# A change to a kernel

A Trainium2 kernel in raw Bass. Each change is traced through the code before it is run; then its result is given, and at the end why.

## The inputs

From the reference program:

~~~python
kernel_name = 'mk_recurrent_d1_jaxref_r4_b4a310'
~~~

The reference program's inputs, by name, type and shape:

~~~text
L0_attn_x: float32 [8, 512, 512]
L0_attn_Wq: float32 [512, 512]
L0_attn_Wk: float32 [512, 512]
L0_attn_Wv: float32 [512, 512]
L0_attn_Wo: float32 [512, 512]
L0_ffn_w_fc: float32 [2048, 512]
L0_ffn_w_proj: float32 [512, 2048]
~~~

## The kernel

This version passes the check below. Parts that the changes do not touch are left out, as marked.

~~~python
from contextlib import ExitStack
import concourse.bass as bass
from concourse import mybir
F32 = mybir.dt.float32
F16 = mybir.dt.float16
BF16 = mybir.dt.bfloat16
ALU = mybir.AluOpType
ACT = mybir.ActivationFunctionType
AX_X = mybir.AxisListType.X
P = 128
NB, S, D = 8, 512, 512
H, DK = 16, 32
NF = DK // 2
F = 4 * D
NT = S // P
ND = D // P
FC = F // P
HS = P // NF
GH = P // DK
NG = H // GH
KS = 3 * DK
SPLITS = 3
KM = KS + SPLITS
INV_GROW = 4096.0
# ... lines 25 to 30 stand in the diff
ROUNDS += [r for h in range(0, H, 4) for r in ((0, h, 4), (1, h, 2), (1, h + 2, 2))]
NR = len(ROUNDS)
SHORT = [r for r in range(NR) if ROUNDS[r][0] == 0]
LONG = [r for r in range(NR) if ROUNDS[r][0] > 0]
SUM_LAG = 2
UP_BANKS = (1, 0, 2)
# ... lines 37 to 42 left out
NSQ = len(SQ_SLOTS)
# ... lines 44 to 47 left out
N_ABS = 8
# ... lines 49 to 56 left out
LAST_BANKS = (3, 4, 5, 0)
DOWN_PER_HEAD = 4
DOWN_BEFORE_MAXIMA = DOWN_BESIDE_SCORES + 8
X_BANKS = (3, 4, 5, 2)
def program(nc, x, w_q, w_k, w_v, w_o, w_fc, w_proj, rope_cos, rope_sin, out, norm_row):
    with ExitStack() as ctx:
        def sb(name, shape, dt):
            return ctx.enter_context(nc.sbuf_tensor(name, shape, dt))
        def sem(name):
            return ctx.enter_context(nc.semaphore(name))
        qkT = sb("qkT", [P, 2, 2, ND, 2, 2, P], F16)
        voT = sb("voT", [P, 2, 2, ND, D], F16)
        fcT = sb("fcT", [P, ND, F], F16)
        projT = sb("projT", [P, FC, D], F16)
# ... lines 71 to 78 left out
        xr_buf = sb("xr_buf", [P, NT, D], F32)
        x_sb = xr_buf[:]
        rope_sum = xr_buf[:].rearrange("p (a b) t -> p a b t", a=2)
        xh_buf = sb("xh_buf", [P, NT, D], F32)
        xhat = xh_buf[:]
        xT = sb("xT", [P, 2, ND, S], F16)
# ... lines 85 to 104 left out
        v_sb = sb("v_sb", [P, NT, D], F32)
        ctxT = sb("ctxT", [P, 2, NG, S], F16)
        gate = sb("gate", [P, NT, D], F32)
        resid = sb("resid", [P, 2, D], F32)
        w_rowsum = sb("w_rowsum", [P, D], F16)
        ident16 = sb("ident16", [P, P], F16)
        ident32 = sb("ident32", [P, P], F32)
        mask_q = sb("mask_q", [P, P], BF16)
        selector = sb("selector", [SPLITS * H, H, DK], F16)
        ones32 = sb("ones32", [P, 1], F32)
# ... lines 115 to 121 left out
        w_part = ffn[:].rearrange("p k t -> p (k t)")[:, 0:2 * N_ABS]
        w_all = sb("w_all", [P, 6], F32)
        scl = sb("scl", [P, 20], F32)
        raw_attn = [gate[:], ctxT[:].rearrange("p a b t -> p (a b t)").bitcast(F32).rearrange("p (a t) -> p a t", a=ND),
                    v_sb[:], xhat]
        raw_fc = stacks[:].rearrange("p a h t -> p (a h t)").bitcast(F32).rearrange("p (c d) -> p c d", c=FC)
# ... lines 128 to 135 stand in the diff
        st_region = [banks[:, 0:3, :].rearrange("p b c -> p (b c)"), banks[:, 3:6, :].rearrange("p b c -> p (b c)")]
        w_dma = [sem(f"w_dma{i}") for i in range(6)]
        tab_dma, ones_dma = sem("tab_dma"), sem("ones_dma")
        consts = sem("consts")
        w_max_ready, w_max_all = sem("w_max_ready"), sem("w_max_all")
# ... lines 141 to 149 stand in the diff
        resid_dma = [sem("resid_dma0"), sem("resid_dma1")]
        stack_dma = [sem("stack_dma0"), sem("stack_dma1")]
        bn_ready, mv_ready, ln_step = sem("bn_ready"), sem("mv_ready"), sem("ln_step")
        xhat_ready, row_dma, rows_dma = sem("xhat_ready"), sem("row_dma"), sem("rows_dma")
        xT_ps, xhi_ready, xlo_ready = sem("xT_ps"), sem("xhi_ready"), sem("xlo_ready")
        rope_row_ready = sem("rope_row_ready")
        qk_ps, rope_prod_ready, rope_sum_ready = sem("qk_ps"), sem("rope_prod_ready"), sem("rope_sum_ready")
# ... lines 157 to 168 left out
        selector_step = sem("selector_step")
        maxT_ps, maxT_ready = sem("maxT_ps"), sem("maxT_ready")
        sums_read, ffn_step, var_ready, rstd_ready = sem("sums_read"), sem("ffn_step"), sem("var_ready"), sem("rstd_ready")
        ln_ready = sem("ln_ready")
        centred, tanh_ready, gate_ready = sem("centred"), sem("tanh_ready"), sem("gate_ready")
        st_ps, probs_ready, probs_masked, pv_ps = sem("st_ps"), sem("probs_ready"), sem("probs_masked"), sem("pv_ps")
# ... lines 175 to 181 stand in the diff
        n_first = len(units)
        units += [("fc", o) for o in range(0, FC, 2)]
        units += [("proj", o, f) for o in (0, 2, 1, 3) for f in range(0, 4, 2)]
        n_tern = len(units) - n_first
        units += [("attn", 3, o) for o in range(ND)]
        n_units = len(units)
# ... lines 188 to 207 stand in the diff
            return raw_proj[:, unit[1], unit[2] * 512:(unit[2] + 2) * 512]
        block = ctx.enter_context(nc.Block())
        @block.sync
        def _(sp):
            def load_weight(raw, w, n):
                sp.dma_start(raw, w.rearrange("(c p) d -> p c d", p=P)).then_inc(w_dma[n], 16)
# ... lines 214 to 238 left out
            def body(b, first=False, last=False):
# ... lines 240 to 245 left out
                for pair in range(4):
# ... lines 247 to 249 left out
                    if pair % 2 == 0 and first:
                        sp.wait_ge(w_unit_ready, n_first + FC // 4 * (1 + pair // 2))
# ... lines 252 to 256 left out
                    for third, part in enumerate(order):
                        for half in range(2):
                            row = third * DK + half * NF
                            sp.dma_start(stack[row:row + NF, heads, :], split_buf[:, pair % 2, 2 * part + half, :]
# ... lines 261 to 285 left out
            sp.wait_ge(out_dma, NB * NT * 16)
        @block.tensor
        def _(pe):
            pe.wait_ge(consts, 1)
            def turn_weights(first, end):
# ... lines 291 to 300 stand in the diff
                    mm.then_inc(w_turned, 1)
            def spread_largest(k, m, bank):
                pe.wait_ge(w_max_ready, k + 1)
# ... lines 304 to 310 stand in the diff
                for f in range(FC):
                    mm = pe.matmul(banks[:, 7, :], ones16[:], projT[:, f, :], start=(f == 0), stop=(f == FC - 1))
                mm.then_inc(rowsum_ps, 1)
            def three_products(out_ap, hi_lo, n, key):
                for c in range(n):
                    for k, (a, r) in enumerate(((0, 0), (0, 1), (1, 0))):
                        lhs, rhs = hi_lo(a, r, c)
                        mm = pe.matmul(out_ap, lhs, rhs, start=(c == 0 and k == 0), stop=(c == n - 1 and k == 2))
                return mm
            def out_projection(b):
                for t in range(NT):
# ... lines 322 to 325 left out
                    three_products(banks[:, 6 + t % 2, :],
                                   lambda a, r, c: (ctxT[:, a, c, t * P:(t + 1) * P], voT[:, 1, r, c, :]),
                                   NG, "o").then_inc(wo_ps, 1)
            def turn_tokens(b, t, first=False):
# ... lines 330 to 334 left out
                for c in range(ND):
                    mm = pe.transpose(banks[:, X_BANKS[t], c * P:(c + 1) * P], xhat[:, t, c * P:(c + 1) * P], ident32[:])
                mm.then_inc(xT_ps, 1)
            def last_out_products(b, t, groups):
                for c in groups:
                    for k, (a, r) in enumerate(((0, 0), (0, 1), (1, 0))):
                        mm = pe.matmul(banks[:, LAST_BANKS[t], :], ctxT[:, a, c, t * P:(t + 1) * P], voT[:, 1, r, c, :],
                                       start=(c == 0 and k == 0), stop=(c == NG - 1 and k == 2))
                return mm
# ... lines 344 to 350 left out
            def body(b, first=False, last=False):
                for t in range(NT):
                    pe.wait_ge(xlo_ready, b * NT + t + 1)
                    if t == 0 and first:
                        pe.wait_ge(w_kept, ND)
# ... lines 356 to 359 left out
                    three_products(banks[:, t % 2, :],
                                   lambda a, r, c: (xT[:, a, c, t * P:(t + 1) * P], voT[:, 0, r, c, :]),
                                   ND, "v").then_inc(v_ps, 1)
# ... lines 363 to 366 left out
                for pair in range(4):
                    if pair >= 2:
                        pe.wait_ge(rope_prod_ready, b * 16 + 4 * (pair - 2) + 4)
                    if first:
                        pe.wait_ge(w_kept, ND + 2 * pair + 2)
                    for half in range(2):
                        three_products(banks[:, 2 + 2 * (pair % 2) + half, :],
                                       lambda a, r, c: (qkT[:, pair // 2, r, c, pair % 2, half, :], xT[:, a, c, :]),
# ... lines 375 to 386 stand in the diff
                    out_projection(b - 1)
                def score_round(r):
                    i, h0, n = ROUNDS[r]
                    if S_BANKS[r % NSB] in UP_BANKS and r < NSB:
                        pe.wait_ge(sq_ready, b * FC + UP_END[S_BANKS[r % NSB]])
                    if r == 0:
                        for s in stack_dma:
                            pe.wait_ge(s, (b + 1) * 192)
                        pe.wait_ge(rope_prod_ready, b * 16 + 16)
# ... lines 396 to 400 left out
                    bank = banks[:, S_BANKS[r % NSB], 0:n * keys]
# ... lines 402 to 406 left out
                    else:
                        diagonal = bank.rearrange("p (h k) -> p h k", h=n)[:, :, i * P:keys]
                        mask = mask_q[:].unsqueeze(1).broadcast_to([P, n, P])
                    pe.matmul(diagonal, ident16[:], mask, start=False, stop=True).then_inc(s_ps, 1)
                for f in range(FC):
                    if f < 2:
                        pe.wait_ge(v_ready, b * NT + 3 + f)
                    elif f < NUB:
                        pe.wait_ge(rope_prod_ready, b * 16 + 12)
# ... lines 416 to 424 stand in the diff
                                           start=(c == 0 and part == 0), stop=(c == ND - 1 and part == 1))
# ... lines 426 to 431 stand in the diff
                    for t in range(NT):
                        if t == 0:
                            if not first:
                                pe.wait_ge(scaled_ready, b * NT)
                            pe.wait_ge(sq_ready, b * FC + FC - 2)
# ... lines 437 to 443 left out
                        for f, part in order:
# ... lines 445 to 448 left out
                            if t < NT - 1:
                                pe.matmul(banks[:, 0, t:t + 1], lhs, ones16[:, 0:1], **ends)
                            mm = pe.matmul(banks[:, 6 + t % 2, :], lhs, projT[:, f, :], **ends)
                            if ends["stop"]:
                                mm.then_inc(down_ps, 1)
# ... lines 454 to 469 left out
                for i in range(NT):
                    mm = pe.transpose(banks16[0:SPLITS * H, 1, i * P:(i + 1) * P],
                                      max_parts[:, i].rearrange("p s h -> p (s h)"), ident16[:])
                mm.then_inc(maxT_ps, 1)
                for f in range(FC):
                    for part in range(2):
                        pe.matmul(banks[:, 0, NT - 1:NT], hid[:, part, f, S - P:S], ones16[:, 0:1],
                                  start=(f == 0 and part == 0), stop=(f == FC - 1 and part == 1))
                pe.wait_ge(sq_added, b * (FC - 1) + FC - 1)
                for t in range(NT):
                    mm = pe.matmul(banks[:, 0, NT + t:NT + t + 1], sq_sum[:, t * P:(t + 1) * P], ones32[:], start=True, stop=True)
                mm.then_inc(sq_ps, 1)
# ... lines 482 to 486 left out
                def scores(h):
# ... lines 488 to 496 left out
                    for j in (0, 1, 3, 2):
                        at, n = KEY_COLS[j], S - j * P
                        mm = pe.matmul(ps[:, at:at + n], k_stack[0:KM, h, j * P:(j + 1) * P], q_stack[0:KM, h, j * P:S],
                                       start=True, stop=True)
                    mm.then_inc(st_ps, 1)
                def turn_inverses():
                    pe.wait_ge(inv_split, b + 1)
                    pe.wait_ge(centred, b * NT + NT - 1)
                    for i in range(NT):
                        mm = pe.transpose(banks16[0:SPLITS * H, 6, i * P:(i + 1) * P],
                                          inv_parts[:, i].rearrange("p s h -> p (s h)"), ident16[:])
                    mm.then_inc(invT_ps, 1)
                def weigh(g, j):
# ... lines 510 to 518 left out
                    if j == 1:
                        if g == 0:
                            pe.wait_ge(centred, b * NT + NT)
                        pe.matmul(banks[:, 7, :], selector[:, GH * g:GH * (g + 1), :].rearrange("p h d -> p (h d)"), invT,
                                  start=True, stop=True).then_inc(spread_ps, 1)
                    at, n = KEY_COLS[j], S - j * P
                    for k in range(GH):
                        head = GH * g + k
                        mm = pe.matmul(banks[k * DK:(k + 1) * DK, 6, j * P:S], v_sb[:, j, head * DK:(head + 1) * DK],
                                       probs[:, g % 2, k, at:at + n], start=(j == 0), stop=(j == NT - 1),
                                       tile_position=(0, k * DK))
                    if j == NT - 1:
                        mm.then_inc(pv_ps, 1)
# ... lines 532 to 556 left out
            turn_weights(0, ND)
# ... lines 558 to 562 left out
                body(b)
            body(NB - 1, last=True)
            last_out_projection(NB - 1)
        @block.scalar
        def _(act):
            def keep_weights(u):
# ... lines 569 to 582 stand in the diff
                    if m >= 2:
                        mm = nc.scalar.copy(voT[:, m - 2, :, :, o * P:(o + 1) * P], src)
                    for part, half in [(p, h) for p in range(2) for h in range(2)] if m < 2 else []:
                        part_src = src[:, part].rearrange("p c (h f two) -> p c f h two", h=GH, two=2)[:, :, :, :, half]
                        dst = qkT[:, m, part, :, o // 2, half, :].rearrange("p c (f h) -> p c f h", h=HS)
                        mm = nc.scalar.copy(dst[:, :, :, GH * (o % 2):GH * (o % 2) + GH], part_src)
                mm.then_inc(w_kept, 1)
            def sum_magnitudes(k):
                width = F * D // P // N_ABS
                if k == 0:
                    act.wait_ge(w_dma[5], 16)
                else:
# ... lines 595 to 606 stand in the diff
                                     bias=ln[:, 7, t:t + 1]).then_inc(xhat_ready, 1)
            def split_tokens(b):
                for t in range(NT):
                    act.wait_ge(xT_ps, b * NT + t + 1)
                    nc.scalar.copy(xT[:, 0, :, t * P:(t + 1) * P],
                                   banks[:, X_BANKS[t], :].rearrange("p (c n) -> p c n", c=ND)).then_inc(xhi_ready, 1)
            for t in range(NT):
                normalise(0, t)
            for u in range(ND):
                keep_weights(u)
            split_tokens(0)
            def body(b, first=False, last=False):
                for t in range(NT):
                    act.wait_ge(v_ps, b * NT + t + 1)
                    nc.scalar.activation(v_sb[:, t, :], banks[:, t % 2, :], ACT.Copy, scale=norm_c[:, t:t + 1]).then_inc(v_ready, 1)
                    for u in TURNS_AFTER_V[t] if first else []:
# ... lines 623 to 642 stand in the diff
                            act.wait_ge(stack_dma[pair % 2], b * 192 + 96)
# ... lines 644 to 649 stand in the diff
                    if b == 1 and f == 0:
                        act.wait_ge(w_unit_ready, n_units)
                    if f > NSQ:
                        act.wait_ge(sq_added, b * (FC - 1) + f - NSQ)
                    dst = sq_sum[:] if f == 0 else squares[f % NSQ]
                    nc.scalar.activation(dst, banks[:, UP_BANKS[f % NUB], :], ACT.Square, scale=col(INV_G)).then_inc(sq_ready, 1)
                for f in range(FC):
# ... lines 657 to 671 stand in the diff
                square(FC - 1)
                if first:
                    act.wait_ge(rowsum_ps, 1)
                    nc.scalar.copy(w_rowsum[:], banks[:, 7, :]).then_inc(rowsum_kept, 1)
                for r, (i, h0, n) in enumerate(ROUNDS):
                    keys = (i + 1) * P
                    if r in SHORT:
                        act.wait_ge(shifted, b * len(SHORT) + SHORT.index(r) + 1)
                        block = banks[:, S_BANKS[r % NSB], 0:n * keys]
                        nc.scalar.activation(block, block, ACT.Exp, scale=col(EXP_SCALE)).then_inc(short_exp, 1)
                    else:
# ... lines 683 to 686 left out
                        for k in range(n):
                            block = banks[:, S_BANKS[r % NSB], k * keys:(k + 1) * keys]
                            mm = nc.scalar.activation(block, block, ACT.Exp, scale=col(EXP_SCALE),
                                                      bias=exp_bias[:, i, h0 + k:h0 + k + 1],
                                                      accum_out=row_sum[:, i, h0 + k:h0 + k + 1])
                        mm.then_inc(sum_ready, 1)
                    if r in KEEP_DOWN:
                        t = KEEP_DOWN.index(r)
                        act.wait_ge(down_ps, b * NT + t + 1)
                        nc.scalar.copy(gate[:, t, :], banks[:, 6 + t % 2, :]).then_inc(down_kept, 1)
                def split_context(g):
                    act.wait_ge(ctx_ready, b * NG + g + 1)
                    nc.scalar.copy(ctxT[:, 0, g, :], ctx_f32[:, g % 2, :]).then_inc(ctx_hi, 1)
                for h in range(H):
# ... lines 701 to 706 left out
                    nc.scalar.activation(probs[:, g % 2, h % GH, :], st_region[(h + 1) % 2][:, 0:PROBS], ACT.Exp,
                                         scale=col(EXP_SCALE)).then_inc(probs_ready, 1)
# ... lines 709 to 713 left out
                for t in range(NT):
                    act.wait_ge(centred, b * NT + NT)
                    nc.scalar.activation(tanh_sb[:, t, :], gate[:, t, :], ACT.Tanh,
                                         scale=gate_scale[:, 0, t:t + 1]).then_inc(tanh_ready, 1)
# ... lines 718 to 723 left out
        def _(dve):
            def largest(m):
                dve.wait_ge(w_dma[m], 16)
                nc.vector.tensor_reduce(w_all[:, m:m + 1], raw_attn[m].rearrange("p c d -> p (c d)"), AX_X, ALU.max,
# ... lines 728 to 731 left out
            def split_weights(u):
                _, m, o = units[u]
                if 4 <= u:
                    dve.wait_ge(w_turned, u - 3)
                nc.vector.tensor_scalar(ring(u)[:, 0, :], raw_attn[m][:, o, :], col(INV + m), None, ALU.mult).then_inc(w_hi_ready, 1)
                dve.wait_ge(w_hi_ready, u + 1 if u < n_first else u + 1 - n_tern)
                nc.vector.scalar_tensor_tensor(ring(u)[:, 1, :], raw_attn[m][:, o, :], col(INV + m), ring(u)[:, 0, :],
                                               ALU.mult, ALU.subtract).then_inc(w_unit_ready, 1)
            def total_magnitudes(m):
                if m == 0:
                    dve.wait_ge(w_abs_dve, N_ABS)
                else:
                    dve.wait_ge(w_abs_part, N_ABS)
                nc.vector.tensor_reduce(w_all[:, 4 + m:5 + m], w_part[:, N_ABS * m:N_ABS * (m + 1)], AX_X, ALU.add).then_inc(w_abs_ready, 1)
            def ffn_scales(m):
                def step(k, ins):
                    ins.then_inc(ffn_scl_step, 1)
# ... lines 749 to 769 stand in the diff
                attn_step(at + 1, nc.vector.tensor_reduce(col(m), banks[:, bank, 0:P], AX_X, ALU.max))
                attn_step(at + 2, nc.vector.tensor_scalar(col(m), col(m), floor, None, ALU.max))
                attn_step(at + 3, nc.vector.reciprocal(col(INV + m), col(m)))
            def out_weights():
                largest(3)
                scale_of(3, 3, 6, 1e-30)
                attn_step(14, nc.vector.tensor_tensor(col(SVO), col(S_V), col(S_O), ALU.mult))
                nc.vector.tensor_scalar(gate_scale[:, 1, :], gate_scale[:, 0, :], col(SVO), None, ALU.mult).then_inc(ffn_step, 1)
                dve.wait_ge(ffn_step, 7)
                for u in ou:
                    split_weights(u)
            def absolute_sum(k):
                width = F * D // P // N_ABS
# ... lines 783 to 788 stand in the diff
                scale_of(0, 2, 1, 1e-30)
                scale_of(1, 0, 2, 1e-12)
                for u in range(ND):
                    split_weights(u)
                largest(1)
                split_tokens(0)
                scale_of(2, 1, 1, 1e-12)
# ... lines 796 to 802 stand in the diff
                attn_step(10, nc.vector.scalar_tensor_tensor(col(EXP_SCALE), col(S_Q), DK ** -0.5 / ROPE_SHRINK ** 2, col(S_K),
# ... lines 804 to 810 stand in the diff
                if t == 0:
                    dve.wait_ge(x_dma, b * 16 + 16)
                nc.vector.bn_stats(bn[:, t, :], x_sb[:, t, :]).then_inc(bn_ready, 1)
            def join_statistics(b):
                dve.wait_ge(bn_ready, b * NT + NT)
# ... lines 816 to 821 left out
            def split_parts(parts, value, factor, ready, count, done):
                def step(k, ins):
                    ins.then_inc(ready, 1)
                    dve.wait_ge(ready, count + k)
                step(1, nc.vector.tensor_scalar(parts[:, :, 0, :], value, factor, None, ALU.mult))
                step(2, nc.vector.scalar_tensor_tensor(part_rest[:], value, factor, parts[:, :, 0, :], ALU.mult, ALU.subtract))
                step(3, nc.vector.tensor_copy(parts[:, :, 1, :], part_rest[:]))
                nc.vector.tensor_tensor(parts[:, :, 2, :], part_rest[:], parts[:, :, 1, :], ALU.subtract).then_inc(done, 1)
            def scale_by_gate(b, sums, final=False):
# ... lines 831 to 833 left out
                for t in range(NT):
                    dve.wait_ge(wo_ps, b * NT + t + 1)
                    nc.vector.scalar_tensor_tensor(result[:, t, :], banks[:, LAST_BANKS[t] if final else 6 + t % 2, :],
                                                   gate_scale[:, 1, t:t + 1], gate[:, t, :], ALU.mult, ALU.mult).then_inc(scaled_ready, 1)
                    if final and t:
                        dve.wait_ge(last_x_dma, 16)
                        dve.wait_ge(scaled_ready, b * NT + t + 1)
                        nc.vector.tensor_tensor(result[:, t, :], result[:, t, :], xhat[:, t, :], ALU.add).then_inc(last_ready, 1)
            def normalise(b):
                dve.wait_ge(ln_ready, b + 1)
                for t in range(NT):
                    nc.vector.tensor_scalar(xhat[:, t, :], x_sb[:, t, :], ln[:, 6, t:t + 1], ln[:, 7, t:t + 1],
                                            ALU.mult, ALU.add).then_inc(xhat_ready, 1)
            def split_tokens(b):
                for t in range(NT):
                    dve.wait_ge(xhi_ready, b * NT + t + 1)
                    tile = xT[:, :, :, t * P:(t + 1) * P]
                    nc.vector.tensor_tensor(tile[:, 1], banks[:, X_BANKS[t], :].rearrange("p (c n) -> p c n", c=ND), tile[:, 0],
                                            ALU.subtract).then_inc(xlo_ready, 1)
            def rope_rows(b):
                dve.wait_ge(rows_dma, b * 16 + 16)
                for k in (1, 0):
                    nc.vector.tensor_tensor(rope_row[:, k, :], norm_rows, rope_tab[:, k, :], ALU.mult).then_inc(rope_row_ready, 1)
            def body(b, first=False, last=False):
# ... lines 858 to 860 left out
                for pair in range(4):
# ... lines 862 to 866 left out
                    for k, (half, table) in enumerate(((0, 0), (1, 1), (0, 1), (1, 0))):
                        nc.vector.tensor_tensor(rope_prods[:, k, :], banks[:, 2 + 2 * (pair % 2) + half, :], rope_row[:, table, :],
                                                ALU.mult).then_inc(rope_prod_ready, 1)
                    if pair >= 2:
                        dve.wait_ge(rot_lo_ready, b * 8 + 2 * (pair - 2) + 2)
                    dve.wait_ge(rope_prod_ready, b * 16 + 4 * pair + 4)
                    for half, op in enumerate((ALU.subtract, ALU.add)):
                        nc.vector.tensor_tensor(rope_sum[:, pair % 2, half, :], rope_prods[:, 2 * half, :], rope_prods[:, 2 * half + 1, :],
                                                op).then_inc(rope_sum_ready, 1)
                    if pair == 0 and first:
                        ffn_scales(0)
                    if pair == 3 and first:
# ... lines 879 to 885 stand in the diff
                    i, h0, n = ROUNDS[r]
                    return banks[:, S_BANKS[r % NSB], 0:n * (i + 1) * P].rearrange("p (h k) -> p h k", h=n)
                def maxima(r):
                    i, h0, n = ROUNDS[r]
                    dve.wait_ge(s_ps, b * NR + r + 1)
                    nc.vector.tensor_reduce(row_max[:, i, h0:h0 + n], scores_of(r), AX_X, ALU.max).then_inc(max_ready, 1)
                    if 1 <= r <= BIAS_DVE:
                        bi, bh, bn_ = ROUNDS[r - 1]
                        dve.wait_ge(max_ready, b * NR + r)
                        nc.vector.tensor_scalar(exp_bias[:, bi, bh:bh + bn_], row_max[:, bi, bh:bh + bn_], col(EXP_SCALE), -1.0,
                                                ALU.mult, ALU.mult).then_inc(exp_bias_dve, 1)
                    if r in SHORT:
                        dve.wait_ge(max_ready, b * NR + r + 1)
                        nc.vector.tensor_tensor(scores_of(r), scores_of(r),
                                                row_max[:, i, h0:h0 + n].unsqueeze(2).broadcast_to([P, n, P]),
                                                ALU.subtract).then_inc(shifted, 1)
                    if r - SUM_LAG in SHORT:
                        i, h0, n = ROUNDS[r - SUM_LAG]
                        dve.wait_ge(short_exp, b * len(SHORT) + SHORT.index(r - SUM_LAG) + 1)
                        nc.vector.tensor_reduce(row_sum[:, i, h0:h0 + n], scores_of(r - SUM_LAG), AX_X, ALU.add).then_inc(short_summed, 1)
                for f in range(FC):
                    if f % (FC // 2) == 0 and first:
                        dve.wait_ge(w_unit_ready, n_first + n_tern - (0 if f else n_tern // 4))
                    dve.wait_ge(gelu_ready, b * FC + f + 1)
                    up = banks[:, UP_BANKS[f % NUB], :]
                    nc.vector.tensor_scalar(hid[:, 0, f, :], up, col(INV_G), None, ALU.mult).then_inc(hid_hi_ready, 1)
                    dve.wait_ge(hid_hi_ready, b * FC + f + 1)
# ... lines 913 to 919 stand in the diff
                        join_statistics(b + 1)
                    if f >= FC - EARLY:
                        maxima(f - (FC - EARLY))
                for r in range(EARLY, NR):
                    maxima(r)
# ... lines 925 to 936 left out
                nc.vector.tensor_scalar(ffn[:, 0:2, :].rearrange("p k t -> p (k t)"), banks[:, 0, 0:2 * NT], 1.0 / F, None,
                                        ALU.mult).then_inc(sums_read, 1)
                dve.wait_ge(sums_read, b + 1)
                n_step = 7
                def step(k, ins):
                    ins.then_inc(ffn_step, 1)
                    dve.wait_ge(ffn_step, b * n_step + k)
                step(1, nc.vector.tensor_tensor(msq, mean, mean, ALU.mult))
                step(2, nc.vector.tensor_tensor(var, ex2, msq, ALU.subtract))
                nc.vector.tensor_scalar(var_eps, var, col(BIT_EPS_G), None, ALU.add).then_inc(var_ready, 1)
                step(3, nc.vector.tensor_scalar(neg_mean, mean, -1.0, None, ALU.mult))
                step(4, nc.vector.reciprocal(var_inv, var))
                step(5, nc.vector.tensor_tensor(nan_if_0, var, var_inv, ALU.mult))
                dve.wait_ge(rstd_ready, b + 1)
                step(6, nc.vector.scalar_tensor_tensor(gate_scale[:, 0, :], rstd, col(HALF_GP), nan_if_0, ALU.mult, ALU.mult))
                if not first:
                    step(7, nc.vector.tensor_scalar(gate_scale[:, 1, :], gate_scale[:, 0, :], col(SVO), None, ALU.mult))
# ... lines 954 to 956 left out
                nc.vector.reciprocal(row_sum[:], row_sum[:]).then_inc(inv_ready, 1)
                dve.wait_ge(inv_ready, b + 1)
                split_parts(inv_parts, row_sum[:], INV_GROW, inv_step, b * 3, inv_split)
                for t in range(NT):
# ... lines 961 to 967 left out
                    nc.vector.scalar_tensor_tensor(gate[:, t, :], w_rowsum[:], neg_mean[:, t:t + 1],
                                                   gate[:, t, :] if t < 2 else banks[:, 6 + t % 2, :],
                                                   ALU.mult, ALU.add).then_inc(centred, 1)
                def finish_context(g):
# ... lines 972 to 976 left out
                    nc.vector.tensor_copy(inv_spread, banks[:, 7, :]).then_inc(spread_kept, 1)
                    dve.wait_ge(spread_kept, b * NG + g + 1)
                    dve.wait_ge(pv_ps, b * NG + g + 1)
                    nc.vector.tensor_tensor(ctx_f32[:, g % 2, :], banks[:, 6, :], inv_spread, ALU.mult).then_inc(ctx_ready, 1)
                def finish_gate(t):
                    dve.wait_ge(tanh_ready, b * NT + t + 1)
                    nc.vector.scalar_tensor_tensor(gate[:, t, :], tanh_sb[:, t, :], 1.0, gate[:, t, :],
                                                   ALU.add, ALU.mult).then_inc(gate_ready, 1)
# ... lines 985 to 1000 left out
        def _(pool):
            nc.gpsimd.memset(ones32[:], 1.0)
            nc.gpsimd.memset(ones16[:], 1.0)
            nc.gpsimd.memset(ident16[:], 0.0)
            nc.gpsimd.memset(ident32[:], 0.0)
# ... lines 1006 to 1009 left out
            for ident in (ident16, ident32):
# ... lines 1011 to 1018 left out
            def normalise(b, first=False):
                mean, var = mean_var[:, :, 0], mean_var[:, :, 1]
                a1, r1, sq, v2, a2, r2, rr, shift = (ln[:, k, :] for k in range(8))
                def step(k, ins):
                    ins.then_inc(ln_step, 1)
                    pool.wait_ge(ln_step, b * LN_STEPS + 1 + k)
# ... lines 1025 to 1028 left out
                step(1, nc.gpsimd.tensor_scalar(a1, var, LN_EPS, None, ALU.add))
                step(2, nc.gpsimd.tensor_tensor(r1, a1, minus_half[:], ALU.pow))
                step(3, nc.gpsimd.tensor_tensor(sq, r1, r1, ALU.mult))
                step(4, nc.gpsimd.tensor_tensor(v2, sq, var, ALU.mult))
                step(5, nc.gpsimd.tensor_scalar(a2, v2, BIT_EPS, None, ALU.add))
                step(6, nc.gpsimd.tensor_tensor(r2, a2, minus_half[:], ALU.pow))
                step(7, nc.gpsimd.tensor_tensor(rr, r1, r2, ALU.mult))
                step(8, nc.gpsimd.tensor_tensor(shift, mean, rr, ALU.mult))
                step(9, nc.gpsimd.tensor_tensor(norm_c[:], a2, r2, ALU.mult))
                nc.gpsimd.tensor_scalar(shift, shift, -1.0, None, ALU.mult).then_inc(ln_ready, 1)
            def add_x(b, t):
                pool.wait_ge(resid_dma[t % 2], b * 32 + 16 * (t // 2) + 16)
                pool.wait_ge(scaled_ready, b * NT + t + 1)
                nc.gpsimd.tensor_tensor(result[:, t, :], result[:, t, :], resid[:, t % 2, :], ALU.add).then_inc(result_ready, 1)
            def body(b, first=False, last=False):
                for pair in range(4):
                    for half in range(2):
                        pool.wait_ge(rot_hi_ready, b * 8 + 2 * pair + half + 1)
                        nc.gpsimd.tensor_tensor(split_buf[:, pair % 2, 2 + half, :], rope_sum[:, pair % 2, half, :],
                                                split_buf[:, pair % 2, half, :], ALU.subtract).then_inc(rot_lo_ready, 1)
# ... lines 1049 to 1051 left out
                for f in range(1, FC):
# ... lines 1053 to 1055 left out
                    nc.gpsimd.tensor_tensor(sq_sum[:], sq_sum[:], squares[f % NSQ], ALU.add).then_inc(sq_added, 1)
                    if f in RESIDUAL_AFTER and not first:
                        add_x(b - 1, RESIDUAL_AFTER[f])
                for r in LONG[BIAS_DVE:]:
                    i, h0, n = ROUNDS[r]
                    pool.wait_ge(max_ready, b * NR + r + 1)
                    nc.gpsimd.tensor_scalar(exp_bias[:, i, h0:h0 + n], row_max[:, i, h0:h0 + n], col(EXP_SCALE), -1.0, ALU.mult, ALU.mult
# ... lines 1063 to 1075 left out
                def split_context(g):
                    pool.wait_ge(ctx_hi, b * NG + g + 1)
                    nc.gpsimd.tensor_tensor(ctxT[:, 1, g, :], ctx_f32[:, g % 2, :], ctxT[:, 0, g, :], ALU.subtract).then_inc(ctx_lo, 1)
# ... lines 1079 to 1093 left out
            nc.gpsimd.tensor_tensor(result[:, 0, :], result[:, 0, :], xhat[:, 0, :], ALU.add).then_inc(result_ready, 1)
# ... lines 1095 to 1100 left out
def kernel(**inputs):
# ... lines 1102 to 1112 left out
    args.append(nc.dram_tensor("out_0_dram", (NB, S, D), F32, kind="ExternalOutput").ap())
# ... lines 1114 to 1117 left out
~~~

## The check

Each version is built for the chip and then run in the instruction-level simulator with its race detector on. The run must end, and the outputs must be finite and agree with the reference within bounds. A version can fail by a data race, a semaphore race, a deadlock, NaN or inf, wrong values, a read of memory that it has not written, or a refusal by the build. The simulator fills memory that was never written with NaN and refuses most reads of bytes that still belong to an earlier tile.

## Change 1, to the kernel above

~~~diff
--- before.py
+++ after.py
@@ -25,6 +25,7 @@
 ROPE_SHRINK = 1.0 / 16
 LN_EPS, BIT_EPS = 1e-5, 1e-6
 MASKED = -1e30
+LIFT = 1.5 * 2 ** 23
 KEY_COLS = [0, 512, 1024, 896]
 PROBS = 1280
 ROUNDS = [(i, h, 1) for i in (3, 2) for h in range(H)]
@@ -128,8 +129,8 @@
         raw_proj = arena_f[:, 0:8192].rearrange("p (c d) -> p c d", c=ND)
         rings = [split_buf[:].rearrange("p a (b s) t -> p (a b) s t", s=2),
                  arena_f[:, 0:2048].bitcast(F16).rearrange("p (b s t) -> p b s t", b=4, s=2)]
-        soft_below = gate[:].rearrange("p (s a) t -> p s (a t)", s=2)
-        soft_both = ctxT[:].rearrange("p a b t -> p (a b t)").bitcast(F32).rearrange("p (s c) -> p s c", s=2)
+        rounded = [gate[:].rearrange("p (s a) t -> p s (a t)", s=2),
+                   ctxT[:].rearrange("p a b t -> p (a b t)").bitcast(F32).rearrange("p (s c) -> p s c", s=2)]
         magnitudes = resid[:].rearrange("p a t -> p (a t)")
         banks = ctx.enter_context(nc.psum_tensor("banks", [P, 8, 512], F32))
         banks16 = banks[:].rearrange("p b c -> p (b c)").bitcast(F16).rearrange("p (b c) -> p b c", b=8)
@@ -141,9 +142,8 @@
         w_abs_part, w_abs_dve, w_abs_ready, w_abs_all = sem("w_abs_part"), sem("w_abs_dve"), sem("w_abs_ready"), sem("w_abs_all")
         attn_scl_step, ffn_scl_step = sem("attn_scl_step"), sem("ffn_scl_step")
         w_hi_ready, w_unit_ready = sem("w_hi_ready"), sem("w_unit_ready")
-        w_soft = sem("w_soft")
         w_turned, w_kept = sem("w_turned"), sem("w_kept")
-        thresholds = sem("thresholds")
+        divisors = sem("divisors")
         rowsum_ps, rowsum_kept = sem("rowsum_ps"), sem("rowsum_kept")
         x_dma, out_dma, max_dma = sem("x_dma"), sem("out_dma"), sem("max_dma")
         last_x_dma, last_ready = sem("last_x_dma"), sem("last_ready")
@@ -175,7 +175,7 @@
         spread_ps, spread_kept, ctx_ready = sem("spread_ps"), sem("spread_kept"), sem("ctx_ready")
         ctx_hi, ctx_lo = sem("ctx_hi"), sem("ctx_lo")
         S_Q, S_K, S_V, S_O, INV, EXP_SCALE, SVO = 0, 1, 2, 3, 4, 8, 9
-        G_FC, G_PROJ, INV_G, THR, MTHR, BIT_EPS_G, HALF_GP = 10, 11, 12, 13, 15, 17, 18
+        G_FC, G_PROJ, INV_G, DIV, INV_DIV, BIT_EPS_G, HALF_GP, MINUS_LIFT = 10, 11, 12, 13, 15, 17, 18, 19
         def col(c):
             return scl[:, c:c + 1]
         units = [("attn", m, o) for m in (2, 0, 1) for o in range(ND)]
@@ -188,20 +188,25 @@
         fu = [n_first + k for k in range(n_tern)]
         ou = [n_first + n_tern + k for k in range(ND)]
         TURNS_AFTER_V = [[], [4], [5], [6, 7]]
-        TURNS_AFTER_QK = [[8, 9], [10, 11], [], [], fu[0:1], fu[1:2], fu[2:3], fu[3:4]]
-        TURNS_IN_UP = {1: fu[4:12], 4: fu[12:13], 6: fu[13:14], 8: fu[14:15], 10: fu[15:16]}
-        MADE_AFTER_ROPE = [fu[0:1], fu[1:4], [], fu[4:12]]
-        MADE_AFTER_UP = {1: fu[12:13], 3: fu[13:14], 5: fu[14:15], 7: fu[15:16]}
+        TURNS_AFTER_QK = [[8, 9], [10, 11], [], [], fu[0:2], fu[2:3], fu[3:4], fu[4:5]]
+        TURNS_IN_UP = {0: fu[5:7], 1: fu[7:8], 2: fu[8:10], 3: fu[10:11], 4: fu[11:12], 6: fu[12:13], 7: fu[13:14], 8: fu[14:15], 9: fu[15:16]}
+        MADE_AFTER_ROPE = [fu[0:2], fu[2:5], fu[5:8], fu[8:12]]
+        MADE_AFTER_UP = {3: fu[12:13], 4: fu[13:14], 5: fu[14:15], 6: fu[15:16]}
+        PROJ_SUMS_BEFORE_ROPE = [(), (0, 1, 2), (3, 4), ()]
+        KEPT_BEFORE_ROPE = [[], fu[0:2], fu[2:5], []]
+        KEPT_IN_UP = {0: fu[5:7], 1: fu[7:8], 2: fu[8:10], 3: fu[10:11], 4: fu[11:12], 6: fu[12:13], 7: fu[13:14], 8: fu[14:15], 9: fu[15:16]}
         OUT_TURNS_AFTER_QK = [[], ou[0:1], ou[1:2], ou[2:3], ou[3:4], [], [], []]
         OUT_KEPT_BEFORE_ROPE = [ou[0:1], ou[1:3], ou[3:4], []]
         def turn_bank(u):
             if u < 3:
                 return (6, 7, 0)[u]
             if n_first <= u < n_first + n_tern:
-                return 3 if u - n_first > 4 and u % 2 else 6
+                return 6 if u % 2 == n_first % 2 else 0 if u < n_first + 4 else 3
             return 6 + (u + 1) % 2
         def ring(u):
             return rings[u >= n_first][:, u % 4]
+        def rounded_unit(u):
+            return rounded[u // 2 % 2][:, u % 2, :]
         def raw_part(unit):
             if unit[0] == "fc":
                 return raw_fc[:, unit[1]:unit[1] + 2, :].rearrange("p o d -> p (o d)")
@@ -291,10 +296,12 @@
                 for u in range(first, end):
                     pe.wait_ge(w_unit_ready, u + 1)
                     if u >= 3:
-                        pe.wait_ge(w_kept, u - 2 if u < 5 else u - 1 if u < n_first or turn_bank(u) != turn_bank(u - 1) else u)
+                        pe.wait_ge(w_kept, u - 2 if u < 5 else u if u == n_first else u - 1)
+                    if u == n_first + 5:
+                        pe.wait_ge(rope_prod_ready, 16)
                     for k in range(8 if n_first <= u < n_first + n_tern else 0):
                         mm = pe.transpose(banks[:, turn_bank(u) + k // 4, (k % 4) * P:(k % 4 + 1) * P],
-                                          soft_both[:, u % 2, k * P:(k + 1) * P], ident32[:])
+                                          rounded_unit(u)[:, k * P:(k + 1) * P], ident32[:])
                     for k in range(8 if u < n_first or u >= n_first + n_tern else 0):
                         mm = pe.transpose(banks16[:, turn_bank(u), k * P:(k + 1) * P],
                                           ring(u)[:, k // 4, (k % 4) * P:(k % 4 + 1) * P], ident16[:])
@@ -304,7 +311,7 @@
                 pe.matmul(banks[:, bank, 0:P], w_all[:, m:m + 1].broadcast_to([P, P]), ident32[:], start=True, stop=True).then_inc(w_max_all, 1)
             def add_magnitudes(m):
                 pe.wait_ge(w_abs_ready, m + 1)
-                pe.matmul(banks[:, 0, m:m + 1], ones32[:].broadcast_to([P, P]), w_all[:, 4 + m:5 + m], start=True, stop=True
+                pe.matmul(banks[:, 5 * m, 0:1], ones32[:].broadcast_to([P, P]), w_all[:, 4 + m:5 + m], start=True, stop=True
                           ).then_inc(w_abs_all, 1)
             def ternary_row_sums():
                 pe.wait_ge(w_kept, n_first + n_tern)
@@ -375,12 +382,10 @@
                                        ND, "qk").then_inc(qk_ps, 1)
                         for u in TURNS_AFTER_QK[2 * pair + half] if first else []:
                             turn_weights(u, u + 1)
-                        if first and (pair, half) == (0, 1):
+                        if first and (pair, half) == (1, 0):
                             add_magnitudes(0)
                         for u in OUT_TURNS_AFTER_QK[2 * pair + half] if b == 1 else []:
                             turn_weights(u, u + 1)
-                if first:
-                    add_magnitudes(1)
                 if b == 1:
                     pe.wait_ge(w_kept, n_units)
                 if not first:
@@ -416,9 +421,7 @@
                     else:
                         pe.wait_ge(sq_ready, b * FC + f - NUB + 1)
                     if first:
-                        pe.wait_ge(w_kept, n_first + f // 2 + 1)
-                    if first and f == 1:
-                        pe.wait_ge(ffn_scl_step, 5)
+                        pe.wait_ge(w_kept, n_first + max(f // 2 + 1, 4))
                     for c in range(ND):
                         for part in range(2):
                             mm = pe.matmul(banks[:, UP_BANKS[f % NUB], :], fcT[:, c, f * P:(f + 1) * P], xT[:, part, c, :],
@@ -426,6 +429,8 @@
                     mm.then_inc(fc_ps, 1)
                     for u in TURNS_IN_UP.get(f, []) if first else []:
                         turn_weights(u, u + 1)
+                    if first and f == 0:
+                        add_magnitudes(1)
                     if f >= FC - EARLY:
                         score_round(f - (FC - EARLY))
                 def down():
@@ -569,14 +574,14 @@
                 unit = units[u]
                 act.wait_ge(w_turned, u + 1)
                 if unit[0] != "attn":
-                    both = banks[:, turn_bank(u):turn_bank(u) + 2, :].rearrange("p b c -> p (b c)")
+                    lifted = banks[:, turn_bank(u):turn_bank(u) + 2, :].rearrange("p b c -> p (b c)")
                 if unit[0] == "fc":
                     dst = fcT[:, :, unit[1] * P:(unit[1] + 2) * P].rearrange("p c (o n) -> p o c n", o=2)
-                    mm = nc.scalar.activation(dst, both.rearrange("p (o c n) -> p o c n", o=2, c=ND), ACT.Sign, bias=col(MTHR))
+                    mm = nc.scalar.activation(dst, lifted.rearrange("p (o c n) -> p o c n", o=2, c=ND), ACT.Sign, bias=col(MINUS_LIFT))
                 elif unit[0] == "proj":
                     _, o, f = unit
-                    mm = nc.scalar.activation(projT[:, 4 * f:4 * f + 8, o * P:(o + 1) * P], both.rearrange("p (f n) -> p f n", f=8),
-                                              ACT.Sign, bias=col(MTHR + 1))
+                    mm = nc.scalar.activation(projT[:, 4 * f:4 * f + 8, o * P:(o + 1) * P], lifted.rearrange("p (f n) -> p f n", f=8),
+                                              ACT.Sign, bias=col(MINUS_LIFT))
                 else:
                     _, m, o = unit
                     src = banks16[:, turn_bank(u), :].rearrange("p (s c n) -> p s c n", s=2, c=ND)
@@ -595,12 +600,6 @@
                     act.wait_ge(w_abs_part, k)
                 nc.scalar.activation(magnitudes, raw_proj.rearrange("p c d -> p (c d)")[:, k * width:(k + 1) * width], ACT.Abs,
                                      accum_out=w_part[:, N_ABS + k:N_ABS + k + 1]).then_inc(w_abs_part, 1)
-            def below_softly(u):
-                k, m = u - n_first, int(units[u][0] == "proj")
-                act.wait_ge(thresholds, m + 1)
-                if k >= 2:
-                    act.wait_ge(w_unit_ready, u - 1)
-                nc.scalar.activation(soft_below[:, u % 2, :], raw_part(units[u]), ACT.Relu, scale=-1.0, bias=col(MTHR + m)).then_inc(w_soft, 1)
             def normalise(b, t):
                 act.wait_ge(ln_ready, b + 1)
                 nc.scalar.activation(xhat[:, t, :], x_sb[:, t, :], ACT.Identity, scale=ln[:, 6, t:t + 1],
@@ -623,20 +622,7 @@
                         keep_weights(u)
                 for u in range(2 * ND, 3 * ND) if first else []:
                     keep_weights(u)
-                for pair in range(4):
-                    if first and pair == 1:
-                        for u in fu[0:2]:
-                            below_softly(u)
-                        for k in range(2):
-                            sum_magnitudes(k)
-                    if first and pair == 2:
-                        for u in fu[0:4]:
-                            below_softly(u + 2)
-                            keep_weights(u)
-                        for k in range(2, N_ABS):
-                            sum_magnitudes(k)
-                    for u in OUT_KEPT_BEFORE_ROPE[pair] if b == 1 else []:
-                        keep_weights(u)
+                def split_rotated(pair):
                     for half in range(2):
                         act.wait_ge(rope_sum_ready, b * 8 + 2 * pair + half + 1)
                         if half == 0 and pair >= 2:
@@ -644,6 +630,17 @@
                         if half == 0 and pair == 0 and not first:
                             act.wait_ge(ctx_lo, b * NG)
                         nc.scalar.copy(split_buf[:, pair % 2, half, :], rope_sum[:, pair % 2, half, :]).then_inc(rot_hi_ready, 1)
+                for pair in range(3 if first else 4):
+                    for k in PROJ_SUMS_BEFORE_ROPE[pair] if first else []:
+                        sum_magnitudes(k)
+                    for n, u in enumerate(KEPT_BEFORE_ROPE[pair] if first else []):
+                        keep_weights(u)
+                        if pair == 2 and n == 1:
+                            for k in range(5, N_ABS):
+                                sum_magnitudes(k)
+                    for u in OUT_KEPT_BEFORE_ROPE[pair] if b == 1 else []:
+                        keep_weights(u)
+                    split_rotated(pair)
                 nc.scalar.preload_act_table(ACT.Gelu)
                 def square(f):
                     act.wait_ge(hid_lo_ready, b * FC + f + 1)
@@ -657,15 +654,10 @@
                     act.wait_ge(fc_ps, b * FC + f + 1)
                     up = banks[:, UP_BANKS[f % NUB], :]
                     nc.scalar.activation(up, up, ACT.Gelu, scale=col(G_FC)).then_inc(gelu_ready, 1)
+                    for u in KEPT_IN_UP.get(f, []) if first else []:
+                        keep_weights(u)
                     if first and f == 0:
-                        for u in fu[4:12]:
-                            below_softly(u + 2)
-                            keep_weights(u)
-                    if first and f in (4, 6, 8, 10):
-                        u = fu[12 + (f - 4) // 2]
-                        if f < 8:
-                            below_softly(u + 2)
-                        keep_weights(u)
+                        split_rotated(3)
                     if f >= 1:
                         square(f - 1)
                 nc.scalar.preload_act_table(ACT.Exp)
@@ -749,21 +741,21 @@
                     dve.wait_ge(ffn_scl_step, 4 * m + k)
                 dve.wait_ge(w_abs_all, m + 1)
                 gamma = col(G_FC + m)
-                step(1, nc.vector.tensor_scalar(gamma, banks[:, 0, m:m + 1], 1.0 / (F * D), None, ALU.mult))
-                step(2, nc.vector.tensor_scalar(col(THR + m), gamma, BIT_EPS, 0.5, ALU.add, ALU.mult))
+                step(1, nc.vector.tensor_scalar(gamma, banks[:, 5 * m, 0:1], 1.0 / (F * D), None, ALU.mult))
+                step(2, nc.vector.tensor_scalar(col(DIV + m), gamma, BIT_EPS, None, ALU.add))
                 if m == 0:
                     step(3, nc.vector.reciprocal(col(INV_G), gamma))
                     step(4, nc.vector.scalar_tensor_tensor(col(BIT_EPS_G), col(INV_G), BIT_EPS, col(INV_G), ALU.mult, ALU.mult))
                 else:
                     step(3, nc.vector.tensor_scalar(col(HALF_GP), gamma, 0.5, None, ALU.mult))
-                nc.vector.tensor_scalar(col(MTHR + m), col(THR + m), -1.0, None, ALU.mult).then_inc(thresholds, 1)
-                dve.wait_ge(thresholds, m + 1)
-            def ternary(u):
+                nc.vector.reciprocal(col(INV_DIV + m), col(DIV + m)).then_inc(divisors, 1)
+                dve.wait_ge(divisors, m + 1)
+            def round_weights(u):
                 k, m = u - n_first, int(units[u][0] == "proj")
-                dve.wait_ge(w_soft, k + 1)
-                dve.wait_ge(w_turned, u - 1 if k >= 2 else n_first)
-                nc.vector.scalar_tensor_tensor(soft_both[:, u % 2, :], raw_part(units[u]), col(THR + m), soft_below[:, u % 2, :],
-                                               ALU.max, ALU.subtract).then_inc(w_unit_ready, 1)
+                if k >= 4:
+                    dve.wait_ge(w_turned, u - 3)
+                nc.vector.tensor_scalar(rounded_unit(u), raw_part(units[u]), col(INV_DIV + m), LIFT,
+                                        ALU.mult, ALU.add).then_inc(w_unit_ready, 1)
             def scale_of(k, m, bank, floor):
                 at = 3 * k + (k == 3)
                 dve.wait_ge(w_max_all, k + 1)
@@ -783,6 +775,7 @@
                 nc.vector.tensor_reduce(w_part[:, k:k + 1], raw_fc.rearrange("p c d -> p (c d)")[:, k * width:(k + 1) * width],
                                         AX_X, ALU.add, apply_absolute_value=True).then_inc(w_abs_dve, 1)
             def first_weights():
+                nc.vector.memset(col(MINUS_LIFT), -LIFT)
                 statistics(0)
                 largest(2)
                 largest(0)
@@ -796,7 +789,7 @@
                 for u in range(ND, 3 * ND - 2):
                     split_weights(u)
                 dve.wait_ge(w_dma[4], 16)
-                for k in range(N_ABS // 2):
+                for k in range(N_ABS - 2):
                     absolute_sum(k)
                 for u in range(3 * ND - 2, 3 * ND):
                     split_weights(u)
@@ -804,7 +797,7 @@
                                                              ALU.mult, ALU.mult))
                 dve.wait_ge(tab_dma, 32)
                 rope_rows(0)
-                for k in range(N_ABS // 2, N_ABS):
+                for k in range(N_ABS - 2, N_ABS):
                     absolute_sum(k)
                 total_magnitudes(0)
             def token_statistics(b, t):
@@ -879,7 +872,7 @@
                         total_magnitudes(1)
                         ffn_scales(1)
                     for u in MADE_AFTER_ROPE[pair] if first else []:
-                        ternary(u)
+                        round_weights(u)
                 if not first:
                     scale_by_gate(b - 1, b * 8 + 8)
                 def scores_of(r):
@@ -913,7 +906,7 @@
                     nc.vector.scalar_tensor_tensor(hid[:, 1, f, :], up, col(INV_G), hid[:, 0, f, :],
                                                    ALU.mult, ALU.subtract).then_inc(hid_lo_ready, 1)
                     for u in MADE_AFTER_UP.get(f, []) if first else []:
-                        ternary(u)
+                        round_weights(u)
                     if f in STATS_AFTER and not first and not last:
                         token_statistics(b + 1, STATS_AFTER.index(f))
                     if f == FC - EARLY - 1 and not first and not last:
~~~

### Trace

1. Inventory of the diff.
- `LIFT = 1.5 * 2**23`. `rounded` is a pair of fp32 views, over `gate` and over `ctxT`. `soft_below` and `soft_both` go.
- Semaphores `w_soft` and `thresholds` go; `divisors` comes. `scl` columns: DIV 13-14, INV_DIV 15-16, MINUS_LIFT 19.
- New turn, make and keep schedules. `turn_bank` uses pair 0-1 for the odd units below `n_first + 4`.
- PE: new `w_kept` count, a `rope_prod_ready` wait, `add_magnitudes` on banks 0 and 5 at new places, the `ffn_scl_step` wait removed, `w_kept` floor of 4 ternary units.
- ACT: Sign with bias -LIFT, `below_softly` removed, `split_rotated(3)` moved after gelu 0 in the first batch.
- DVE: memset of column 19, reciprocals, `round_weights`, absolute sums regrouped 6 and 2.

2. Shapes and columns. Units 0-11 are attn, 12-19 fc, 20-27 proj, 28-31 out. `scl` is `[P, 20]`, so column 19 fits and BIT_EPS_G at 17 is clear of 15-16. `gate` is 4*512 fp32, giving two slots of 1024. `ctxT` is 4096 fp16, which is 2048 fp32, also two slots of 1024. One unit is 1024 elements, so the shapes agree.

3. Arithmetic. `raw * INV_DIV + LIFT` lands where one fp32 ulp is 1, so the add rounds to the nearest integer. The identity transpose carries the fp32 value, and Sign of (x - 12582912) gives -1, 0 or 1, which is the clipped rounding. DIV is gamma + BIT_EPS, twice the old threshold, so the cut stays at half of it. A product with a reciprocal can differ only for weights within an ulp or so of a cut. No visible value fault.

4. Who writes MINUS_LIFT before ACT reads it? The memset is the first DVE instruction of `first_weights`. ACT reads after `w_turned >= 13`, which needs `w_unit_ready >= 13` from a much later DVE instruction. The Trainium skill (PSUM page, engine vs sequencer instructions) gives VectorE a strict FIFO queue, and many semaphore waits stand between. INV_DIV is followed by `dve.wait_ge(divisors, m + 1)`, and DIV is covered by step 2.

5. Does a rounded slot get overwritten before PE reads it? `u // 2 % 2` and `u % 2` give a period of four: 12, 13 in gate, 14, 15 in ctxT, 16 again in gate slot 0. For k >= 4 the wait is `w_turned >= u - 3`: unit 16 waits 13, so unit 12 is turned; unit 27 waits 24, so unit 23 is turned. The raw w_q and w_k in those buffers were last read by DVE in splits 4-11, and DVE's own `w_abs_dve` wait in `total_magnitudes(0)`, after those splits and before unit 12 is made, covers these reads. The first later gate copy by ACT follows its keep of unit 27, so PE has read every slot.

6. Banks 0-1 in the rope phase. `add_magnitudes(0)` writes bank 0 after pair 1 half 0, behind `w_kept >= 4 + 2*1 + 2 = 8`. ACT keeps unit 7 after the last v activation, so the v read of bank 0 is done. DVE reads bank 0 in `ffn_scales(0)` before making units 12 and 13, and PE turns 13 into banks 0-1 only at `w_unit_ready >= 14`. Unit 15 waits `w_kept >= 14`, hence 13 is kept. The up product f=0 writes bank 1 with `w_kept >= 16`, so unit 15 is read out. The old `ffn_scl_step` wait is not missed, since m=1 now uses bank 5.

7. Banks 3-7. Unit 12 waits `w_kept >= 12`, covering units 10 and 11 in banks 7 and 6. Units 14, 16, 18 wait 13, 15, 17, so their predecessor in 6-7 is kept. Unit 17 enters banks 3-4, used by pair 2 half 1 and pair 3 half 0; `rope_prod_ready >= 16` covers both. The same wait precedes `add_magnitudes(1)` into bank 5, used by pair 3 half 1. Later odd units wait for u-2 kept. The score rounds' waits are partly left out, but units 26 and 27 are now turned and kept no later than before.

8. Can DVE and PE lock at pair 0? DVE waits `w_abs_all >= 1`, supplied after pair 1 half 0. PE gets there with `w_kept >= 8` and no rope wait, as pair < 2. Closed.

9. ACT at pair 1 keeps 12 and 13 before `split_rotated(1)`. PE turns them at pair 2 half 0, needing `rope_prod_ready >= 4` and units 12, 13: both available. At pair 2 ACT keeps 14 (w_turned 15, pair 2 half 1), 15 (16, pair 3 half 0, `rope_prod_ready >= 8`), then sums 5-7, then 16 (17, pair 3 half 1, `w_kept >= 15`). None needs split 2. `split_rotated(2)` waits for pair 0's stack DMAs, which need `w_unit_ready >= 16`; DVE makes 14-16 after pair 1, with 16 needing w_turned 13. Closed.

10. DVE at pair 3 needs `rot_lo_ready` 4, `w_abs_part` 8 and `w_abs_all` 2. The last comes after PE's f=0 product and turns 17, 18. Those need `w_kept` 16, units made 18 and 19 (after pair 2), and `w_kept >= 17`; ACT has kept 16. `rope_prod_ready` 16 precedes `ffn_scales(1)`. No cycle.

11. Up loop. DVE's unit 23 waits w_turned 20, PE's f=1 turn of 19, which needs `w_kept >= 18`. ACT keeps 17 and 18 after gelu 0, before split 3, so it does not depend on hid. f=2: turn 21 needs `w_kept` 20, kept by ACT at f=1 before `square(0)`. f=3: turn 22 needs 21, ACT at f=2 after `square(0)`, which needs only DVE f=0. f=4: turn 23 needs 22. f=6: turn 24 needs unit 24 made at DVE f=3. f=9: turn 27 needs 26, kept at ACT f=7, and its unit made at f=6. Each closes.

12. Raw data lifetime. The DVE wait at f=0 asks `w_unit_ready >= 24`, at f=8 28. New making reaches 24 after pair 3 and 28 at f=6, so DVE never waits on its own future. ACT's reads of raw_proj end before DVE passes `w_abs_part >= 8`. SP's stack waits of 16 and 20 match fc rows 0-7 and 8-15.

13. Moved split 3. It needs rope sums 7-8 and pair 1's stack DMA, neither waiting on the up loop; Pool's `sq_added` work follows it. The left-out lines hold the reload of xr_buf and the square slots, but ACT still performs split 3 before `square(0)`.

14. Weighing. No fault was met. The riskiest new access is unit 17 and the magnitude sum entering banks 3-5, closed by `pe.wait_ge(rope_prod_ready, 16)`. Next is unit 15 before the up product in bank 1, closed by `max(f // 2 + 1, 4)`. The forecast is that the version passes, with residual doubt in the left-out lines.

Verdict before the run: it passes the check (chance of passing: 88 in 100).

### Result

The version passed the check. It also gave the right result on a Trainium2 chip.

## Why change 1 passed

A near version failed with a data race:

~~~text
PsumBankConflict: PSUM bank conflict (core 0): PE WRITE(banks) and the earlier Activation READ(banks) both use PSUM bank 1, partitions 0-31, and nothing orders them: the earlier instruction is Activation instruction #61 and engine PE is only synchronized with Activation instructions through #60.
Prior Instruction I-8781 : ACT Activation wait:S[w_turned]>=16 out=[dt.float16@fcT_set+768:[[8192, 128], [128, 2], [2048, 4], [1, 128]]] in=[dt.float32@banks_set:[[4096, 128], [1, 1024]], dt.float32@scl_set+19:[[20, 128], [1, 1]], 1, 0] func=ActivationFunctionType.Sign  update:S[w_kept]++1
[cut]
~~~

From that version to this one:

~~~diff
--- before.py
+++ after.py
@@ -422,5 +422,5 @@
                         pe.wait_ge(sq_ready, b * FC + f - NUB + 1)
                     if first:
-                        pe.wait_ge(w_kept, n_first + f // 2 + 1)
+                        pe.wait_ge(w_kept, n_first + max(f // 2 + 1, 4))
                     for c in range(ND):
                         for part in range(2):
~~~

The easiest place to break is first-batch unit 15. The new `turn_bank` puts it in banks 0 and 1, and `UP_BANKS = (1, 0, 2)` makes the f=0 up product write bank 1 and f=1 write bank 0. ACT empties unit 15 with `ACT.Sign` and raises `w_kept` to 16.

PE's last earlier `w_kept` wait is in the turn of unit 16. It asks for `u - 1`, that is 15, and so covers keeps only through unit 14. The near version's own wait, `n_first + f // 2 + 1`, asks for 13 at f=0 and f=1, which adds nothing. Its message names this case: an Activation waiting for `w_turned>=16`, reading 1024 elements from the start of `banks`, against a PE write in bank 1, with PE synchronized only through #60 while the read is #61. `max(f // 2 + 1, 4)` raises the wait to 16, which includes that read.

The deciding rule, that two engines' accesses to one bank and quadrant must be ordered, comes from the message and from the Trainium skill's PSUM page. That page says overlapping accesses there raise `PSUM_COLLISION` on the chip.

Banks 3 to 5 are guarded by `pe.wait_ge(rope_prod_ready, 16)` before unit 17 and the second magnitude sum. A version without that line was not run.

The trace in hindsight. The forecast was right. Step 6 decided it: unit 15 sits in banks 0-1, f=0 writes bank 1, and the floor gives `w_kept >= 16`. Step 14 ranked this place second, behind unit 17 in banks 3-5; the near version's run shows that the bank 1 guard is needed. Steps 7 and 13 leaned partly on left-out lines, for the score rounds' waits and for the reload of `xr_buf` and the square slots. The simulator run settles those doubts for the simulator, and the chip run gave the right result. Step 3's remark on weights near a cut is settled only for the tested inputs.

To carry over. When a change moves staged units into PSUM banks that a later product also writes, count, for each bank, the semaphore value that the last reader posts and compare it with the highest wait that the writer has already passed.
